# A change to a kernel

A Trainium2 kernel in raw Bass for eight cores. Each change is traced through the code before it is run; then its result is given, and at the end why.

## The inputs

From the reference program:

~~~python
kernel_name = 'mk_seq_postln_d1_jaxref_1024_b21275'
def setup_inputs(seed: int = 0):
    np.random.seed(seed)
    _w = jnp.asarray
    def _L0_attn_setup():
        import jax, jax.numpy as jnp
        import numpy as np
        B, S, D, K = (4, 4096, 1024, 64)
        key = jax.random.key(seed)
        kx, kq, kk, kv, ko = jax.random.split(key, 5)
        scale = 1.0 / np.sqrt(D)
        return {'x': jax.random.normal(kx, (B, S, D), dtype=jnp.float32), 'Wq': jax.random.uniform(kq, (K, D), dtype=jnp.float32, minval=-scale, maxval=scale), 'Wk': jax.random.uniform(kk, (K, D), dtype=jnp.float32, minval=-scale, maxval=scale), 'Wv': jax.random.uniform(kv, (K, D), dtype=jnp.float32, minval=-scale, maxval=scale), 'Wo': jax.random.uniform(ko, (D, K), dtype=jnp.float32, minval=-1.0 / np.sqrt(K), maxval=1.0 / np.sqrt(K))}
    _L0_attn_in = _L0_attn_setup()
    def _L0_ffn_setup():
        import jax, jax.numpy as jnp
        import numpy as np
        B, S, H, E, K, F = (4, 2048, 1024, 8, 512, 4096)
        key = jax.random.key(seed)
        k0, k1, k2, k3 = jax.random.split(key, 4)
        sc = lambda d: 1.0 / np.sqrt(d).astype(np.float32)
        return {'x': jax.random.normal(k0, (B, S, H), jnp.float32), 'Wg': jax.random.normal(k1, (E, H), jnp.float32) * sc(H), 'W1': jax.random.normal(k2, (E, H, F), jnp.float32) * sc(H), 'b1': jnp.zeros((E, F), jnp.float32), 'W2': jax.random.normal(k3, (E, F, H), jnp.float32) * sc(F), 'b2': jnp.zeros((E, H), jnp.float32)}
    _L0_ffn_in = _L0_ffn_setup()
    _d = {
        "L0_attn_x": _L0_attn_in["x"],
        "L0_attn_Wq": _L0_attn_in["Wq"],
        "L0_attn_Wk": _L0_attn_in["Wk"],
        "L0_attn_Wv": _L0_attn_in["Wv"],
        "L0_attn_Wo": _L0_attn_in["Wo"],
        "L0_ffn_Wg": _L0_ffn_in["Wg"],
        "L0_ffn_W1": _L0_ffn_in["W1"],
        "L0_ffn_b1": _L0_ffn_in["b1"],
        "L0_ffn_W2": _L0_ffn_in["W2"],
        "L0_ffn_b2": _L0_ffn_in["b2"],
    }
    _x0 = _d["L0_attn_x"]
    _d["L0_attn_x"] = jax.random.normal(jax.random.fold_in(jax.random.key(seed), 1), (8, 2048, 1024), dtype=_x0.dtype)
    del _x0
    return _d
~~~

## The kernel

This version passes the check below. Parts that the changes do not touch are left out, as marked.

~~~python
import numpy as np
import ml_dtypes
import concourse.bass as bass
import concourse.mybir as mybir
from concourse.bass_utils import run_bass_kernel_spmd
from contextlib import ExitStack
F32 = mybir.dt.float32
BF16 = mybir.dt.bfloat16
I32 = mybir.dt.int32
AF = mybir.ActivationFunctionType
ALU = mybir.AluOpType
IOA = bass.IndirectOffsetOnAxis
AX = mybir.AxisListType.X
S = 2048
D = 1024
HT = 8
E = 8
F = 4096
FT = 32
QD = 64
KSEL = 512
NCH = S // 128
NG = 4
NS = KSEL // 128
EPS = 1e-5
ROUNDS = 10
ROUNDS0 = 6
RING = 14
NPC = 16
T_FFN = FT + 2 * (3 + NS)
V_FFN = 2 * NS
S_ORDER = [[0, 1, 2, 3], [2, 3, 0, 1]]
AM_OFF = [0, 512, 896, 1152]
EARLY = 6
def piece_done(gi):
    e, k = divmod(gi, NPC)
    if k < 8:
        return e * T_FFN + 4 * (k + 1)
    hh, q = divmod(k - 8, 4)
    base = e * T_FFN + FT + hh * (3 + NS)
    return base + (q + 1 if q < 3 else 3 + NS)
def out_done(e, hh, i):
    return e * T_FFN + FT + hh * (3 + NS) + 3 + i + 1
def build_program():
    nc = bass.Bass("TRN2", target_bir_lowering=False)
    def din(name, shape, dt=F32):
        return nc.dram_tensor(name, shape, dt, kind="ExternalInput").ap()
# ... lines 48 to 58 left out
    cf_d = din("cf", [128, 128])
    step_d = din("step", [128, ROUNDS * 8], I32)
    step0_d = din("step0", [128, ROUNDS0 * 32], I32)
    out_d = nc.dram_tensor("out", [S, D], F32, kind="ExternalOutput").ap()
    x1acc = nc.dram_tensor("x1acc", [S, D], F32, kind="Internal").ap()
    x1bf = nc.dram_tensor("x1bf", [S, D], BF16, kind="Internal").ap()
    with ExitStack() as st_:
        def sb(name, shape, dt=F32):
            return st_.enter_context(nc.sbuf_tensor(name, shape, dt))
        def sem(name):
            return st_.enter_context(nc.semaphore(name))
# ... lines 70 to 73 left out
        outsb = sb("outsb", [128, NS, D], F32)
        pick_a = sb("pick_a", [128, NCH, 128], BF16)
        def h1T(k_):
            return big0[:, k_ * KSEL:(k_ + 1) * KSEL]
# ... lines 78 to 81 left out
        def two_slots(i):
            return ring[:, i:i + 2, :].rearrange("p s f -> p (s f)").bitcast(F32)
# ... lines 84 to 87 left out
        x2 = ring[:, 2:10, :].rearrange("p s f -> p (s f)").bitcast(F32).rearrange(
            "p (c d) -> p c d", d=D)
        xsel = [t.bitcast(F32).rearrange("p (c d) -> p c d", d=D)
                for t in (exg[:].rearrange("p s d -> p (s d)"), exT2[0][:])]
        pre_f = two_slots(6)
        wkvq_f = pre_f[:, 0:1536]
        woT_f = pre_f[0:QD, 1536:2560]
        woN_f = pre_f[:, 2560:3072].rearrange("p (k m) -> p k m", k=HT)
        part = [pre_f[:, 3072 + 128 * i:3200 + 128 * i] for i in range(2)]
        pre_b = exg[:].rearrange("p s d -> p (s d)")
        wkvq_b = pre_b[:, 0:1536].rearrange("p (k m) -> p k m", k=HT)
        KVb = pre_b[:, 1536:2048]
        Qb = [pre_b[0:QD, 2048 + 512 * i:2560 + 512 * i] for i in range(2)]
        woT_b = pre_b[0:QD, 3072:4096]
        pick_f = pick_a[:].rearrange("p c t -> p (c t)").bitcast(F32)
        exp_k = pick_f[0:QD, 0:512]
        exp_q = pick_f[0:QD, 512:1024]
        pre_g = two_slots(4)
        num_f = pre_g[0:QD + 1, 0:512]
        wg_f = pre_g[:, 512:768].rearrange("p (k e) -> p k e", k=HT)
        wg_c = pre_g[:, 768:1024].rearrange("p (k e) -> p k e", k=HT)
        mean_w = pre_g[:, 1024:1152]
        pre_h = pre_g[:, 1152:2560].bitcast(BF16)
        amb = pre_h[:, 0:1280]
        num_b = pre_h[0:QD, 1280:1792]
        kvt = pre_h[:, 1792:2312].rearrange("p (c m) -> p c m", c=4)
        sq_scr = sb("sq_scr", [128, D], BF16)
        state_f = sb("state_f", [QD, QD + 1])
        kv_b = sb("kv_b", [QD, QD + 1], BF16)
        wg_s = sb("wg_s", [128, 32])
        wg_m = sb("wg_m", [128, 32])
        gw_e = sb("gw_e", [QD + 1, 9])
        one_row = sb("one_row", [1, 512], BF16)
        kbias = sb("kbias", [1, 128], BF16)
        ones_b = sb("ones_b", [1, 128], BF16)
        deneps = sb("deneps", [128, NCH])
        rden = sb("rden", [128, NCH])
        gdr = sb("gdr", [128, NCH, E])
        lgx = sb("lgx", [128, NCH, E])
        lg = sb("lg", [128, NCH, E])
        lmax = sb("lmax", [128, NCH])
        esum = sb("esum", [128, NCH])
        erec = sb("erec", [128, NCH])
        e_sb = sb("e_sb", [128, NCH, E])
        sums = sb("sums", [128, NCH, 2])
        ssq = sb("ssq", [128, NCH])
        mean1 = sb("mean1", [128, NCH])
        msq1 = sb("msq1", [128, NCH])
        var1 = sb("var1", [128, NCH])
        ln1 = sb("ln1", [128, NCH])
        rstd1 = sb("rstd1", [128, NCH])
        nmr1 = sb("nmr1", [128, NCH])
        sm_sb = sb("sm_sb", [128, NCH, E])
        sel_a = outsb[:].rearrange("p c d -> p (c d)")
        sel_f = sel_a[:, 0:1536].rearrange("p (n m) -> p n m", m=128)
        step_s = sel_a[:, 1536:1616].bitcast(I32).rearrange("p (r k) -> p r k", k=8)
        step0_s = sel_a[:, 1616:1808].bitcast(I32).rearrange("p (r k) -> p r k", k=32)
        cand0 = sel_a[:, 1808:1840].bitcast(I32)
        kept0 = sel_a[:, 1840:1872]
        thr0 = sel_a[:, 1872:1873]
        past0 = sel_a[:, 1873:1874]
        p0 = sel_a[:, 1888:1904]
        sums0 = sel_a[:, 1904:1968]
        run0 = sel_a[:, 1968:2000]
        rank0 = sel_a[:, 2000:2032]
        slot0_i = sel_a[:, 2032:2048].bitcast(I32)
        ab0_i = sel_a[:, 2048:2080].bitcast(I32)
        cnt0 = sel_a[:, 2080:2096].bitcast(BF16)
        in0 = sel_a[:, 2096:2112].bitcast(BF16)
        ge0 = sq_scr[:, 0:512].rearrange("p (k c) -> p k c", c=NCH)
        prob, gt, eq, gt_run, eq_run, slot_t = [sel_f[:, i, :] for i in range(6)]
        gres = sel_f[:, 6, :].rearrange("p (c e) -> p c e", e=E)
        slot_i = sel_f[:, 7, :].bitcast(I32).rearrange("p (c e) -> p c e", e=E)
        ab_i = sel_f[:, 8:10, :].bitcast(I32).rearrange("p t (c e) -> p t c e", e=E)
        ge = sq_scr[:, 0:896].rearrange("p (k t) -> p k t", k=7)
        gsplit = sb("gsplit", [128, NCH, E, 3], BF16)
        cand = sb("cand", [128, 8], I32)
        cnt = sb("cnt", [128, 8], BF16)
        kept = sb("kept", [128, 8])
        thr = sb("thr", [128, 1])
        zero = sb("zero", [128, 128])
        tot = sb("tot", [128, 2], BF16)
        base = sb("base", [128, 4])
        slot_a = sb("slot_a", [128, NCH, E], BF16)
        slot_b = sb("slot_b", [128, NCH, E], BF16)
        pick_b = sb("pick_b", [128, NCH, NS], BF16)
        pay = sb("pay", [128, NCH, NS, 5], BF16)
        dg = sb("dg", [128, NS, 5])
        gsum = sb("gsum", [128, NS])
        G2 = [sb(f"G{i}", [128, NS]) for i in range(2)]
        idx2 = [sb(f"idx{i}", [128, NS], I32) for i in range(2)]
        b1f = sb("b1f", [128, E, FT])
        b2bf = sb("b2bf", [1, D], BF16)
        b2bc = sb("b2bc", [128, D], BF16)
        cb = sb("cb_s", [128, 1060], BF16)
        cf = sb("cf_s", [128, 128])
        cns = sb("cns", [128, 2])
        identb = cb[:, 0:128]
        cmask = cb[:, 128:640]
        tri_m = cmask[:, 0:128]
        ones_m = cmask[:, 128:256]
        same = cb[:, 640:768]
        before = cb[:, 768:896]
        ids_sb = cb[:, 896:928].rearrange("p (c t) -> p c t", t=2)
        iota_s = cb[:, 928:1060]
        identf = cf[:]
        C_EPS = cns[:, 0:1]
        C_NEG = cns[0:QD, 1:2]
        half_st = sb("half_st", [128, NCH, 12])
        mv = sb("mv", [128, NCH, 2])
        lnv = sb("lnv", [128, NCH])
        rstd2 = sb("rstd2", [128, NCH])
# ... lines 200 to 206 left out
        bank = [st_.enter_context(nc.psum_tensor(f"bank{i}", [128, 512], F32))
# ... lines 208 to 224 left out
        s_woN = sem("s_woN")
        s_step = sem("s_step")
        s_b1 = sem("s_b1")
        s_xn = [sem(f"s_xn{g}") for g in range(NG)]
# ... lines 229 to 269 left out
        s_x1b = sem("s_x1b")
        s_nb = sem("s_nb")
        s_x1st = [sem(f"s_x1st{g}") for g in range(NG)]
        s_probT = sem("s_probT")
        s_cnt0 = sem("s_cnt0")
# ... lines 275 to 300 left out
        s_var2 = sem("s_var2")
        s_ln2 = sem("s_ln2")
        s_rstd2 = sem("s_rstd2")
        s_shift2 = sem("s_shift2")
        s_norm2 = sem("s_norm2")
        s_ost = sem("s_ost")
        s_xsel = sem("s_xsel")
        s_fvar = sem("s_fvar")
        s_fln = sem("s_fln")
        s_frstd = sem("s_frstd")
        s_fshift = sem("s_fshift")
        s_fnorm = sem("s_fnorm")
        s_fout = sem("s_fout")
        s_vself = sem("s_vself")
        block = st_.enter_context(nc.Block())
        @block.sync
        def _(sync):
            def load_xT(g):
                if g >= 2:
                    sync.wait_ge(s_gx, g - 1)
                sync.dma_start(out=xTf[g % 2].rearrange("p k t -> p (k t)"),
                               in_=xT_d[g]).then_inc(s_xT[g], 16)
            def load_xn(g):
                sync.dma_start(
                    out=xn[g],
                    in_=x_d[512 * g:512 * (g + 1), :].rearrange("(c p) d -> p c d", p=128),
                ).then_inc(s_xn[g], 16)
            sync.dma_start(out=wg_f.rearrange("p k e -> p (k e)"),
                           in_=wg_d).then_inc(s_wg, 16)
            sync.dma_start(out=wkvq_f, in_=wkvq_d).then_inc(s_wkvq, 16)
            for h, s_half in ((0, s_xT[0]), (1, s_xTh)):
                sync.dma_start(
                    out=xTf[0][:, 4 * h:4 * h + 4, :].rearrange("p k t -> p (k t)"),
                    in_=xT_d[0, :, 2048 * h:2048 * (h + 1)]).then_inc(s_half, 16)
            sync.dma_start(out=cb[:], in_=cb_d).then_inc(s_cst, 16)
            sync.dma_start(out=woN_f.rearrange("p k m -> p (k m)"),
                           in_=woN_d).then_inc(s_woN, 16)
            load_xT(1)
            sync.dma_start(out=woT_f, in_=woT_d).then_inc(s_woT, 16)
            sync.dma_start(out=cf[:], in_=cf_d).then_inc(s_cst, 16)
            load_xn(0)
            load_xT(2)
            load_xn(1)
            load_xT(3)
            load_xn(2)
            load_xn(3)
            for g in range(NG):
                sync.wait_ge(s_norm, 4 * (g + 1))
                sync.dma_start(
                    out=x1acc[512 * g:512 * (g + 1), :].rearrange("(c p) d -> p c d", p=128),
                    in_=xn[g]).then_inc(s_x1st[g], 16)
                sync.wait_ge(s_nb, 4 * (g + 1))
                sync.dma_start(
                    out=x1bf[512 * g:512 * (g + 1), :].rearrange("(c p) d -> p c d", p=128),
                    in_=x1b[g]).then_inc(s_x1b, 16)
                if g == 1:
                    sync.wait_ge(s_x1st[0], 16)
                    sync.dma_start(out=step_s.rearrange("p r k -> p (r k)"),
                                   in_=step_d).then_inc(s_step, 16)
                    sync.dma_start(out=step0_s.rearrange("p r k -> p (r k)"),
                                   in_=step0_d).then_inc(s_step, 16)
            sync.wait_ge(s_gsc, 16 * NS * (E - 1))
            for c in range(NCH):
                if c % 2 == 0:
                    sync.wait_ge(s_tffn, piece_done((E - 1) * NPC + 2 + c // 2))
                sync.dma_start(out=x2[:, c, :],
                               in_=x1acc[128 * c:128 * (c + 1), :]).then_inc(s_x2ld[c], 16)
            for c in range(NCH):
                sync.wait_ge(s_norm2, c + 1)
                sync.dma_start(out=out_d[128 * c:128 * (c + 1), :],
                               in_=x2[:, c, :]).then_inc(s_ost, 16)
            sync.wait_ge(s_ost, 16 * NCH)
        @block.gpsimd
        def _(gpsimd):
            def wload(gi):
                e, k = divmod(gi, NPC)
                if gi >= RING:
                    gpsimd.wait_ge(s_tffn, piece_done(gi - RING))
                src = w1_d[e, k] if k < 8 else w2_d[e, (k - 8) // 4, (k - 8) % 4]
                gpsimd.dma_start(out=ring[:, gi % RING, :],
                                 in_=src).then_inc(s_wld[gi % RING], 16)
            def gathers(e):
                gpsimd.wait_ge(s_idx, e + 1)
                if e > 0:
                    gpsimd.wait_ge(s_ext, NS * e)
                for sN in range(NS):
                    gpsimd.indirect_dma_start(
                        exg[:, sN, :], None,
                        x1bf, IOA(idx2[e % 2][:, sN:sN + 1], 0),
                    ).then_inc(s_gat0[sN] if e == 0 else s_gat, 16)
            def b2load(e):
                if e > 0:
                    gpsimd.wait_ge(s_b2m, 2 * e)
                gpsimd.dma_start(out=b2bf[:], in_=b2_d[e:e + 1, :]).then_inc(s_b2p, 16)
            def scatter_adds(e):
                if e > 0:
                    gpsimd.wait_ge(s_gsc, 16 * NS * e)
                gpsimd.wait_ge(s_vffn, e * V_FFN + V_FFN)
                for sN in range(NS):
                    gpsimd.indirect_dma_start(
                        x1acc, IOA(idx2[e % 2][:, sN:sN + 1], 0),
                        outsb[:, sN, :], None,
                        compute_op=ALU.add,
                    ).then_inc(s_gsc, 16)
            gpsimd.wait_ge(s_woT, 16)
            gpsimd.tensor_copy(woT_b, woT_f).then_inc(s_woTb, 1)
            b2load(0)
            def cast_hi(g):
                gpsimd.wait_ge(s_xT[g], 16)
                gpsimd.wait_ge(s_xTc, g)
                if g >= 2:
                    gpsimd.wait_ge(s_q, g - 1)
                gpsimd.tensor_copy(xTb[g % 2][:, 4:8, :],
                                   xTf[g % 2][:, 4:8, :]).then_inc(s_xTc, 1)
            def norm(g):
                gpsimd.wait_ge(s_nmr, g + 1)
                for c in range(4 * g, 4 * g + 4):
                    gpsimd.tensor_scalar(xn[g][:, c % 4, :], xn[g][:, c % 4, :],
                                         rstd1[:, c:c + 1], nmr1[:, c:c + 1],
                                         ALU.mult, ALU.add).then_inc(s_norm, 1)
                if g < 2:
                    gpsimd.wait_ge(s_gx, 3)
                else:
                    gpsimd.wait_ge(s_q, g + 1)
                gpsimd.wait_ge(s_norm, 4 * (g + 1))
                for c in range(4):
                    gpsimd.tensor_copy(x1b[g][:, c, :], xn[g][:, c, :]).then_inc(s_nb, 1)
            cast_hi(1)
            cast_hi(2)
            cast_hi(3)
            gpsimd.wait_ge(s_xn[3], 16)
            for gi in range(4):
                wload(gi)
            norm(0)
            norm(1)
            norm(2)
            gpsimd.wait_ge(s_del, 4 * NG)
            wload(4)
            wload(5)
            norm(3)
            gpsimd.wait_ge(s_x1b, 16 * NG)
            gathers(0)
            wload(6)
            wload(7)
            for g in range(NG):
                gpsimd.wait_ge(s_x1st[g], 16)
            for gi in range(8, RING):
                wload(gi)
            for gi in range(RING, E * NPC):
                e, k = divmod(gi - RING, NPC)
                wload(gi)
                if k == 0 and e > 0:
                    scatter_adds(e - 1)
                if k == (3 if e > 0 else 6) and e + 1 < E:
                    gathers(e + 1)
                if k == 8 and e + 1 < E:
                    b2load(e + 1)
            gpsimd.wait_ge(s_ext, NS * E)
            gpsimd.wait_ge(s_gsc, 16 * NS * (E - 1))
            for sN in range(NS):
                gpsimd.indirect_dma_start(
                    xsel[sN // 2][:, sN % 2, :], None,
                    x1acc, IOA(idx2[(E - 1) % 2][:, sN:sN + 1], 0),
                ).then_inc(s_xsel, 16)
            gpsimd.wait_ge(s_ost, 16 * NCH)
            for i in range(NS):
                sN = S_ORDER[1][i]
                gpsimd.wait_ge(s_fnorm, i + 1)
                gpsimd.indirect_dma_start(
                    out_d, IOA(idx2[(E - 1) % 2][:, sN:sN + 1], 0),
                    outsb[:, sN, :], None,
                ).then_inc(s_fout, 16)
            gpsimd.wait_ge(s_fout, 16 * NS)
        @block.tensor
        def _(tensor):
            def mm_kv(g, lo, hi):
                for kt in range(lo, hi):
                    mm = tensor.matmul(bank[0][:], wkvq_b[:, kt, 0:128], xTb[g % 2][:, kt, :],
                                       start=False, stop=(kt == HT - 1))
                return mm
            def mm_q(g, lo, hi):
                for kt in range(lo, hi):
                    mm = tensor.matmul(bank[1][0:QD, :], wkvq_b[:, kt, 128:192],
                                       xTb[g % 2][:, kt, :],
                                       start=False, stop=(kt == HT - 1))
                return mm
            def bias_kv():
                tensor.matmul(bank[0][:], kbias[:], one_row[:], start=True, stop=False)
            def bias_q():
                tensor.matmul(bank[1][0:QD, :], ones_b[0:1, 0:QD], one_row[:],
                              start=True, stop=False)
            def t_kv(g):
                tensor.wait_ge(s_feat, 2 * g - 1)
                tensor.wait_ge(s_vb, g)
                if g >= 2:
                    tensor.wait_ge(s_x1p, 4 * (g - 2) + 1)
                bias_kv()
                tensor.wait_ge(s_xTb, g + 1)
                mm_kv(g, 0, 4)
                tensor.wait_ge(s_xTc, g + 1)
                mm_kv(g, 4, HT).then_inc(s_kv, 1)
            def t_q(g):
                tensor.wait_ge(s_feat, 2 * g)
                bias_q()
                mm_q(g, 0, HT).then_inc(s_q, 1)
            def t_gate(g):
                if g > 0:
                    tensor.wait_ge(s_part, g)
                    tensor.wait_ge(s_amb, 4 * g)
                for kt in range(HT):
                    for c in range(4):
                        mm = tensor.matmul(gx_ps[32 * c:32 * (c + 1), :], wg_c[:, kt, :],
                                           xTf[g % 2][:, kt, 128 * c:128 * (c + 1)],
                                           start=(kt == 0), stop=(kt == HT - 1))
                mm.then_inc(s_gx, 1)
# ... lines 516 to 548 left out
            def t_gd(g):
                if g + 1 < NG:
                    tensor.wait_ge(s_feat, 2 * g + 4)
                tensor.wait_ge(s_part, g + 1)
                tensor.transpose(xt_ps, part[g % 2], identf)
                tensor.wait_ge(s_numf, g + 1)
                for c in range(4):
                    mm = tensor.matmul(gd_ps[:, c, :], num_f[:, 128 * c:128 * (c + 1)], gw_e[:],
                                       start=True, stop=True)
                mm.then_inc(s_gd, 1)
            def t_delta(g, c, b):
                tensor.matmul(bank[b][:], num_b[:, 128 * c:128 * (c + 1)],
                              woT_b[:, 0:512], start=True, stop=True)
                tensor.matmul(bank[b + 1][:], num_b[:, 128 * c:128 * (c + 1)],
                              woT_b[:, 512:1024], start=True, stop=True).then_inc(s_del, 1)
# ... lines 564 to 611 left out
            def t_round(r):
                tensor.wait_ge(s_cnt, r + 1)
                tensor.matmul(bank[3][:, 0:8], same, cnt[:],
                              start=True, stop=True).then_inc(s_sum, 1)
            def t_base():
                tensor.wait_ge(s_tot, 1)
                tensor.matmul(bank[3][:, 0:2], before, tot[:], start=True, stop=True)
                tensor.matmul(bank[3][:, 2:4], same, tot[:],
                              start=True, stop=True).then_inc(s_base, 1)
            def t_slots():
                tensor.wait_ge(s_slot, 1)
                tensor.transpose(bank[2][:, 0:128], slot_t, identf).then_inc(s_slotT, 1)
# ... lines 624 to 633 left out
            def t_dispatch(e):
                tensor.wait_ge(s_pick, e + 1)
                for c in range(NCH):
                    mm = tensor.matmul(ps_gd, pick_a[:, c, :],
                                       pay[:, c, :, :].rearrange("p s v -> p (s v)"),
                                       start=(c == 0), stop=(c == NCH - 1))
                mm.then_inc(s_disp, 1)
            def t_exT(e, sN):
                if e == 0:
                    tensor.wait_ge(s_gat0[sN], 16)
                elif sN == 0:
                    tensor.wait_ge(s_gat, 16 * NS * e)
                if NS * e + sN >= 2:
                    tensor.wait_ge(s_exe, NS * e + sN - 1)
                for kt in range(HT):
                    mm = tensor.transpose(ps_ex[sN % 2][:, 128 * kt:128 * (kt + 1)],
                                          exg[:, sN, 128 * kt:128 * (kt + 1)], identb)
                mm.then_inc(s_ext, 1)
            def t_b2(e, hh):
                tensor.wait_ge(s_b2p, 16 * (e + 1))
                if 2 * e + hh > 0:
                    tensor.wait_ge(s_b2c, 2 * e + hh)
                tensor.matmul(bank[7][:], ones_b[:], b2bf[0:1, 512 * hh:512 * (hh + 1)],
                              start=True, stop=True).then_inc(s_b2m, 1)
            def t_last_half():
                e = E - 1
                for i in range(NS):
                    sN = S_ORDER[1][i]
                    tensor.wait_ge(s_vffn, e * V_FFN + sN + 1)
                    for q in range(4):
                        gi = e * NPC + 12 + q
                        tensor.wait_ge(s_wld[gi % RING], 16 * (gi // RING + 1))
                        for f in range(8):
                            mm = tensor.matmul(PS4[sN][:],
                                               h1T(8 * q + f)[:, 128 * sN:128 * (sN + 1)],
                                               slot[gi % RING][:, f, :],
                                               start=(q == 0 and f == 0),
                                               stop=(q == 3 and f == 7))
# ... lines 672 to 679 left out
            for e in range(E):
                AB = e * FT
                VB = e * V_FFN
                tensor.wait_ge(s_exe, NS * (e + 1))
                for g8 in range(8):
                    if g8 == 2 and 0 < e < E - 1:
                        t_dispatch(e + 1)
                    if (g8 == 3 or g8 == 5) and e > 0:
                        t_b2(e, (g8 - 3) // 2)
                    gi = e * NPC + g8
                    tensor.wait_ge(s_wld[gi % RING], 16 * (gi // RING + 1))
                    for jj in range(4):
                        kk = g8 * 4 + jj
                        if e == 0:
                            if kk % 2 == 0 and kk < 2 * (ROUNDS - 2):
                                t_round(2 + kk // 2)
                            elif kk == 17:
# ... lines 697 to 705 left out
                        for kt in range(HT):
                            mm = tensor.matmul(bank[kk % 2][:],
                                               slot[gi % RING][:, kt, 128 * jj:128 * (jj + 1)],
                                               exT2[e % 2][:, kt * KSEL:(kt + 1) * KSEL],
                                               start=(kt == 0), stop=(kt == HT - 1))
# ... lines 711 to 713 left out
                for hh in range(2):
# ... lines 715 to 717 left out
                    for q in range(4):
                        gi = e * NPC + 8 + 4 * hh + q
                        tensor.wait_ge(s_wld[gi % RING], 16 * (gi // RING + 1))
                        if hh == 0:
                            tensor.wait_ge(s_affn, AB + 8 * (q + 1))
                        for i in range(NS):
# ... lines 724 to 728 left out
                            for f in range(8):
                                mm = tensor.matmul(PS4[sN][:],
                                                   h1T(8 * q + f)[:, 128 * sN:128 * (sN + 1)],
                                                   slot[gi % RING][:, f, :],
                                                   start=(q == 0 and f == 0),
                                                   stop=(q == 3 and f == 7))
# ... lines 735 to 745 left out
        def _(vector):
            vcnt = [0]
            def vg(ins):
                ins.then_inc(s_vself, 1)
                vcnt[0] += 1
                vector.wait_ge(s_vself, vcnt[0])
            def cast_lo(g):
                vector.wait_ge(s_xT[g], 16)
                if g >= 2:
                    vector.wait_ge(s_q, g - 1)
                vector.tensor_copy(xTb[g % 2][:, 0:4, :],
                                   xTf[g % 2][:, 0:4, :]).then_inc(s_xTb, 1)
            def feats(g):
                vector.wait_ge(s_exp, 2 * g + 1)
                if g > 0:
                    vector.wait_ge(s_am, g)
                vector.scalar_tensor_tensor(KVb[0:QD, :], exp_k, 1.0, bank[0][0:QD, :],
                                            ALU.min, ALU.max).then_inc(s_feat, 1)
                vector.wait_ge(s_exp, 2 * g + 2)
                vector.scalar_tensor_tensor(Qb[g % 2], exp_q, 1.0, bank[1][0:QD, :],
                                            ALU.min, ALU.max).then_inc(s_feat, 1)
            def stats_a(g):
                cs = slice(4 * g, 4 * g + 4)
                vg(vector.tensor_tensor(mean1[:, cs], sums[:, cs, 0], sums[:, cs, 1], ALU.add))
                vg(vector.tensor_scalar_mul(mean1[:, cs], mean1[:, cs], 1.0 / D))
                vg(vector.tensor_tensor(msq1[:, cs], mean1[:, cs], mean1[:, cs], ALU.mult))
                vector.wait_ge(s_sq, 4 * g + 4)
                vector.scalar_tensor_tensor(var1[:, cs], ssq[:, cs], 1.0 / D, msq1[:, cs],
                                            ALU.mult, ALU.subtract).then_inc(s_var, 1)
# ... lines 775 to 787 left out
            def stats_c(g):
                cs = slice(4 * g, 4 * g + 4)
                vector.wait_ge(s_esm, g + 1)
                vg(vector.reduce_sum(esum[:, cs].unsqueeze(2), e_sb[:, cs, :], AX))
                vg(vector.reciprocal(erec[:, cs], esum[:, cs]))
                vector.tensor_tensor(
                    sm_sb[:, cs, :], e_sb[:, cs, :],
                    erec[:, cs].unsqueeze(2).broadcast_to((128, 4, E)),
                    ALU.mult).then_inc(s_sm, 1)
# ... lines 797 to 810 left out
            def masks(g):
                vector.wait_ge(s_am, g + 1)
                for j in range(4):
                    n = 128 * (4 - j)
                    vector.tensor_tensor(amb[:, AM_OFF[j]:AM_OFF[j] + n],
                                         am_ps[j], cmask[:, 0:n],
                                         ALU.mult).then_inc(s_amb, 1)
            def x_plus_attn(g, c, b):
                cc = 4 * g + c
                vector.wait_ge(s_del, cc + 1)
                vector.scalar_tensor_tensor(
                    xn[g][:, c, 0:512], bank[b][:], rden[:, cc:cc + 1],
                    xn[g][:, c, 0:512], ALU.mult, ALU.add,
                    accum_out=sums[:, cc, 0:1])
                vector.scalar_tensor_tensor(
                    xn[g][:, c, 512:1024], bank[b + 1][:], rden[:, cc:cc + 1],
                    xn[g][:, c, 512:1024], ALU.mult, ALU.add,
                    accum_out=sums[:, cc, 1:2]).then_inc(s_x1p, 1)
# ... lines 829 to 886 left out
                if e > 0:
                    vector.wait_ge(s_disp, e)
                vector.tensor_tensor(
                    pick_a[:],
                    slot_a[:, :, e].unsqueeze(2).broadcast_to((128, NCH, 128)),
                    iota_s[:, 0:128].unsqueeze(1).broadcast_to((128, NCH, 128)),
                    ALU.is_equal)
                vg(vector.tensor_tensor(
                    pick_b[:],
                    slot_b[:, :, e].unsqueeze(2).broadcast_to((128, NCH, NS)),
                    iota_s[:, 128:128 + NS].unsqueeze(1).broadcast_to((128, NCH, NS)),
                    ALU.is_equal))
                vector.tensor_tensor(
                    pay[:, :, :, 0:2],
                    pick_b[:].unsqueeze(3).broadcast_to((128, NCH, NS, 2)),
                    ids_sb.unsqueeze(2).broadcast_to((128, NCH, NS, 2)),
                    ALU.mult)
                vector.tensor_tensor(
                    pay[:, :, :, 2:5],
                    pick_b[:].unsqueeze(3).broadcast_to((128, NCH, NS, 3)),
                    gsplit[:, :, e, :].unsqueeze(2).broadcast_to((128, NCH, NS, 3)),
                    ALU.mult).then_inc(s_pick, 1)
            def slots_of(e):
                if e >= 2:
                    vector.wait_ge(s_gsc, 16 * NS * (e - 1))
                vector.wait_ge(s_disp, e + 1)
                vg(vector.tensor_copy(dg[:].rearrange("p s v -> p (s v)"), ps_gd))
                vector.scalar_tensor_tensor(idx2[e % 2][:], dg[:, :, 1], 128.0,
                                            dg[:, :, 0], ALU.mult,
                                            ALU.add).then_inc(s_idx, 1)
                vg(vector.tensor_tensor(gsum[:], dg[:, :, 2], dg[:, :, 3], ALU.add))
                vg(vector.tensor_tensor(G2[e % 2][:], gsum[:], dg[:, :, 4], ALU.add))
            def b2_fill(e):
                vector.wait_ge(s_b2c, 2 * e + 2)
                for sN in range(NS):
                    vector.tensor_scalar(outsb[:, sN, :], b2bc[:], G2[e % 2][:, sN:sN + 1],
                                         None, ALU.mult).then_inc(s_b2v, 1)
            def b2_copy(e):
                for hh in range(2):
                    hs = slice(512 * hh, 512 * (hh + 1))
                    vector.wait_ge(s_b2m, 2 * e + hh + 1)
                    vector.tensor_copy(b2bc[:, hs], bank[7][:]).then_inc(s_b2c, 1)
            def gate_part(r):
                if r == 0:
                    vg(vector.tensor_copy(gsplit[:, :, :, 0], sm_sb[:]))
                elif r == 1:
                    vg(vector.tensor_tensor(gres, sm_sb[:], gsplit[:, :, :, 0], ALU.subtract))
                elif r == 2:
                    vg(vector.tensor_copy(gsplit[:, :, :, 1], gres))
                elif r == 3:
                    vg(vector.tensor_tensor(gsplit[:, :, :, 2], gres, gsplit[:, :, :, 1],
                                            ALU.subtract))
            def first_slots():
                vector.wait_ge(s_sm, NG)
                vector.wait_ge(s_step, 32)
                vg(vector.tensor_copy(p0, sm_sb[:, :, 0]))
                vg(vector.memset(thr0, 0.0))
                for r in range(ROUNDS0):
                    vg(vector.tensor_tensor(cand0, thr0.bitcast(I32).broadcast_to((128, 32)),
                                            step0_s[:, r, :], ALU.bitwise_or))
                    vg(vector.tensor_tensor(
                        ge0, p0.unsqueeze(1).broadcast_to((128, 32, NCH)),
                        cand0.bitcast(F32).unsqueeze(2).broadcast_to((128, 32, NCH)),
                        ALU.is_ge))
                    with nc.allow_low_precision(reason="counts up to 16 are exact in bf16"):
                        vector.reduce_sum(cnt0.unsqueeze(2), ge0, AX).then_inc(s_cnt0, 1)
                    gate_part(r)
                    vector.wait_ge(s_sum0, r + 1)
                    vg(vector.scalar_tensor_tensor(kept0, bank[3][:, 0:32], float(KSEL),
                                                   cand0.bitcast(F32),
                                                   ALU.is_ge, ALU.mult))
                    vg(vector.reduce_max(thr0, kept0, AX))
                vector.tensor_scalar(in0[:, 0:NCH], p0, thr0, None, ALU.is_gt)
                vector.tensor_scalar(in0[:, NCH:2 * NCH], p0, thr0, None,
                                     ALU.is_equal).then_inc(s_in0, 1)
                vector.wait_ge(s_rank0, 1)
                vg(vector.tensor_copy(sums0, bank[3][:, 0:64]))
                vector.tensor_tensor_scan(run0[:, 0:16], sums0[:, 32:48], zero[:, 0:16], 0.0,
                                          ALU.add, ALU.add)
                vg(vector.tensor_tensor_scan(run0[:, 16:32], sums0[:, 48:64], zero[:, 0:16], 0.0,
                                             ALU.add, ALU.add))
                vector.tensor_scalar_add(past0, run0[:, 15:16], -4097.0)
                vg(vector.tensor_tensor(rank0, run0, sums0[:, 32:64], ALU.subtract))
                vg(vector.tensor_tensor(rank0, rank0, sums0[:, 0:32], ALU.add))
                vector.wait_ge(s_in0, 1)
                vector.scalar_tensor_tensor(run0[:, 0:16], rank0[:, 0:16], -4097.0,
                                            in0[:, 0:16], ALU.add, ALU.mult)
                vg(vector.scalar_tensor_tensor(run0[:, 16:32], rank0[:, 16:32], past0,
                                               in0[:, 16:32], ALU.add, ALU.mult))
                vg(vector.scalar_tensor_tensor(slot0_i, run0[:, 0:16], 4096.0, run0[:, 16:32],
                                               ALU.add, ALU.add))
                vector.tensor_single_scalar(ab0_i[:, 0:16], slot0_i, 127, ALU.bitwise_and)
                vg(vector.tensor_single_scalar(ab0_i[:, 16:32], slot0_i, 7,
                                               ALU.arith_shift_right))
                vector.tensor_copy(slot_a[:, :, 0], ab0_i[:, 0:16])
                vg(vector.tensor_copy(slot_b[:, :, 0], ab0_i[:, 16:32]))
            def all_slots():
                vector.wait_ge(s_probT, 1)
                vg(vector.tensor_copy(prob, bank[2][:, 0:128]))
                for r in range(ROUNDS):
                    vg(vector.tensor_tensor(cand[:],
                                            thr[:].bitcast(I32).broadcast_to((128, 8)),
                                            step_s[:, r, :], ALU.bitwise_or))
                    with nc.allow_low_precision(reason="counts up to 128 are exact in bf16"):
                        for k in range(1, 8):
                            ins = vector.tensor_scalar(ge[:, k - 1, :], prob,
                                                       cand[:, k:k + 1].bitcast(F32), None,
                                                       ALU.is_ge, ALU.add,
                                                       accum_out=cnt[:, k:k + 1])
                    ins.then_inc(s_cnt, 1)
                    vector.wait_ge(s_sum, r + 1)
# ... lines 998 to 1019 left out
                                            ALU.add, ALU.add).then_inc(s_slot, 1)
                vector.wait_ge(s_slotT, 1)
                vg(vector.tensor_copy(slot_i.rearrange("p c e -> p (c e)"),
                                      bank[2][:, 0:128]))
                vector.tensor_single_scalar(ab_i[:, 0, :, :], slot_i, 127, ALU.bitwise_and)
                vg(vector.tensor_single_scalar(ab_i[:, 1, :, :], slot_i, 7,
                                               ALU.arith_shift_right))
                vector.tensor_copy(slot_a[:], ab_i[:, 0, :, :])
                vg(vector.tensor_copy(slot_b[:], ab_i[:, 1, :, :]))
            first_slots()
            picks(0)
            slots_of(0)
            b2_copy(0)
            all_slots()
            for e in range(E - 1):
                picks(e + 1)
                if e > 0:
                    b2_copy(e)
                slots_of(e + 1)
                if e > 0:
                    vector.wait_ge(s_gsc, 16 * NS * e)
                else:
                    for g in range(NG):
                        vector.wait_ge(s_x1st[g], 16)
                b2_fill(e)
                vector.wait_ge(s_b2v, NS * (e + 1))
                for hh in range(2):
                    for i in range(NS):
                        sN = S_ORDER[hh][i]
                        hs = slice(512 * hh, 512 * (hh + 1))
                        vector.wait_ge(s_tffn, out_done(e, hh, i))
                        vector.scalar_tensor_tensor(outsb[:, sN, hs], PS4[sN][:],
                                                    G2[e % 2][:, sN:sN + 1], outsb[:, sN, hs],
                                                    ALU.mult, ALU.add).then_inc(s_vffn, 1)
            def stats2(c):
                vector.wait_ge(s_x2ld[c], 16)
                vector.bn_stats(half_st[:, c, 0:6], x2[:, c, 0:512])
                vg(vector.bn_stats(half_st[:, c, 6:12], x2[:, c, 512:1024]))
                vector.bn_aggr(mv[:, c, :], half_st[:, c, :]).then_inc(s_var2, 1)
            def shift_of(c):
                vector.wait_ge(s_rstd2, c + 1)
                vector.scalar_tensor_tensor(shift2[:, c:c + 1], mv[:, c, 0:1], -1.0,
                                            rstd2[:, c:c + 1], ALU.mult,
                                            ALU.mult).then_inc(s_shift2, 1)
            def last_half(hh, i):
                e = E - 1
                sN = S_ORDER[hh][i]
                hs = slice(512 * hh, 512 * (hh + 1))
                vector.wait_ge(s_tffn, out_done(e, hh, i))
                vector.scalar_tensor_tensor(outsb[:, sN, hs], PS4[sN][:],
                                            G2[e % 2][:, sN:sN + 1],
                                            xsel[sN // 2][:, sN % 2, hs],
                                            ALU.mult, ALU.add).then_inc(s_vffn, 1)
                vector.wait_ge(s_vffn, e * V_FFN + NS * hh + i + 1)
                vg(vector.bn_stats(fin_st[:, sN, 6 * hh:6 * hh + 6], outsb[:, sN, hs]))
            EARLY_CH = 2
            b2_copy(E - 1)
            vector.wait_ge(s_xsel, 16 * NS)
            vector.wait_ge(s_b2c, 2 * E)
            for sN in range(NS):
                xs = xsel[sN // 2][:, sN % 2, :]
                vector.scalar_tensor_tensor(xs, b2bc[:], G2[(E - 1) % 2][:, sN:sN + 1], xs,
                                            ALU.mult, ALU.add).then_inc(s_b2v, 1)
            stats2(0)
            for c in range(EARLY_CH):
                stats2(c + 1)
                shift_of(c)
            vector.wait_ge(s_b2v, NS * E)
            for i in range(NS):
                last_half(0, i)
            def fin_var(i):
                sN = S_ORDER[1][i]
                last_half(1, i)
                vector.bn_aggr(fin_mv[:, sN, :], fin_st[:, sN, :]).then_inc(s_fvar, 1)
            for c in range(EARLY_CH, NCH):
                if c + 1 < NCH:
                    stats2(c + 1)
                shift_of(c)
                if c in (10, 13):
                    fin_var((c - 10) // 3)
            def fin_shift_of(i):
                sN = S_ORDER[1][i]
                vector.wait_ge(s_frstd, i + 1)
                vector.scalar_tensor_tensor(fin_shift[:, sN:sN + 1], fin_mv[:, sN, 0:1], -1.0,
                                            fin_rstd[:, sN:sN + 1], ALU.mult,
                                            ALU.mult).then_inc(s_fshift, 1)
            fin_shift_of(0)
            fin_shift_of(1)
            fin_var(2)
            fin_shift_of(2)
            fin_var(3)
            fin_shift_of(3)
        @block.scalar
        def _(scalar):
            scalar.dma_start(out=b1f[:].rearrange("p e f -> p (e f)"),
                             in_=b1_d).then_inc(s_b1, 16)
            def exp_kv(g):
                scalar.wait_ge(s_kv, g + 1)
                if g > 0:
                    scalar.wait_ge(s_feat, 2 * g)
                scalar.activation(exp_k, bank[0][0:QD, :], AF.Exp,
                                  bias=C_NEG).then_inc(s_exp, 1)
                if g > 0:
                    scalar.wait_ge(s_am, g)
                scalar.activation(KVb[QD:128, :], bank[0][QD:128, :],
                                  AF.Copy).then_inc(s_vb, 1)
            def exp_of_q(g):
                scalar.wait_ge(s_q, g + 1)
                scalar.activation(exp_q, bank[1][0:QD, :], AF.Exp,
                                  bias=C_NEG).then_inc(s_exp, 1)
            def parts(g):
                scalar.wait_ge(s_gx, g + 1)
                if g >= 2:
                    scalar.wait_ge(s_gd, g - 1)
                scalar.activation(part[g % 2], gx_ps, AF.Copy).then_inc(s_part, 1)
            def squares(g, c):
                cc = 4 * g + c
                scalar.wait_ge(s_x1p, cc + 1)
                if cc > 0:
                    scalar.wait_ge(s_sq, cc)
                scalar.activation(sq_scr[:], xn[g][:, c, :], AF.Square,
                                  accum_out=ssq[:, cc:cc + 1]).then_inc(s_sq, 1)
            def rstd_of_x1(g):
                cs = slice(4 * g, 4 * g + 4)
                scalar.wait_ge(s_var, g + 1)
                scalar.activation(ln1[:, cs], var1[:, cs], AF.Ln,
                                  bias=C_EPS).then_inc(s_ln, 1)
                scalar.wait_ge(s_ln, g + 1)
                scalar.activation(rstd1[:, cs], ln1[:, cs], AF.Exp,
                                  scale=-0.5).then_inc(s_rstd, 1)
            def e_soft(g):
                cs = slice(4 * g, 4 * g + 4)
                scalar.wait_ge(s_lgm, g + 1)
                scalar.activation(e_sb[:, cs, :], lg[:, cs, :], AF.Exp).then_inc(s_esm, 1)
            scalar.wait_ge(s_init, 1)
            exp_kv(0)
            exp_of_q(0)
            parts(0)
            for g in range(NG):
                scalar.wait_ge(s_kvt, g + 1)
                if g > 0:
                    scalar.wait_ge(s_st, g)
                scalar.activation(kvt[:, :, 0:128],
                                  kvt_ps.rearrange("p (c m) -> p c m", c=4),
                                  AF.Copy).then_inc(s_kvts, 1)
                if g == 0:
                    exp_kv(1)
                    exp_of_q(1)
                    parts(1)
                else:
# ... lines 1170 to 1190 left out
            def a_exT(e):
                for sN in range(NS):
                    scalar.wait_ge(s_ext, NS * e + sN + 1)
                    scalar.activation(
                        exT2[e % 2][:].rearrange("p (k s) -> p k s", k=HT)[
                            :, :, 128 * sN:128 * (sN + 1)],
                        ps_ex[sN % 2].rearrange("p (k s) -> p k s", k=HT),
                        AF.Copy).then_inc(s_exe, 1)
# ... lines 1199 to 1207 left out
            def rstd_of(c):
                scalar.wait_ge(s_var2, c + 1)
                scalar.activation(lnv[:, c:c + 1], mv[:, c, 1:2], AF.Ln,
                                  bias=C_EPS).then_inc(s_ln2, 1)
                scalar.wait_ge(s_ln2, c + 1)
                scalar.activation(rstd2[:, c:c + 1], lnv[:, c:c + 1], AF.Exp,
                                  scale=-0.5).then_inc(s_rstd2, 1)
# ... lines 1215 to 1222 left out
            def fin_rstd_of(i):
                sN = S_ORDER[1][i]
                scalar.wait_ge(s_fvar, i + 1)
                scalar.activation(fin_ln[:, sN:sN + 1], fin_mv[:, sN, 1:2], AF.Ln,
                                  bias=C_EPS).then_inc(s_fln, 1)
                scalar.wait_ge(s_fln, i + 1)
                scalar.activation(fin_rstd[:, sN:sN + 1], fin_ln[:, sN:sN + 1], AF.Exp,
                                  scale=-0.5).then_inc(s_frstd, 1)
# ... lines 1231 to 1238 left out
def _consts():
# ... lines 1240 to 1244 left out
    before = same & (i[:, None] // E < i[None, :] // E)
    t = i[:, None] + 128 * np.arange(NCH)[None, :]
    ids = np.stack([t % 128, t // 128], axis=-1).reshape(128, NCH * 2)
    iota = np.tile(np.concatenate([i, np.arange(NS)])[None, :], (128, 1))
    cb = np.concatenate([np.eye(128), cmask, same, before, ids, iota], axis=1).astype(bf)
    cf = np.eye(128).astype(np.float32)
    step = np.arange(8)[None, :] << (27 - 3 * np.arange(ROUNDS))[:, None]
    step = np.tile(step.reshape(1, 8 * ROUNDS), (128, 1)).astype(np.int32)
    step0 = np.arange(32)[None, :] << (25 - 5 * np.arange(ROUNDS0))[:, None]
    step0 = np.tile(step0.reshape(1, 32 * ROUNDS0), (128, 1)).astype(np.int32)
    return dict(cb=cb, cf=cf, step=step, step0=step0)
def _rows_by_tile(w):
    n, m = w.shape
    return np.ascontiguousarray(
        w.reshape(n // 128, 128, m).transpose(1, 0, 2)).reshape(128, -1)
def _w1_tiles(w1):
    w = np.asarray(w1).reshape(E, 8, 128, 8, 512)
    return np.ascontiguousarray(w.transpose(0, 3, 2, 1, 4)).reshape(E, 8, 128, 4096)
def _w2_tiles(w2):
    w = np.asarray(w2).reshape(E, 4, 8, 128, 2, 512)
    return np.ascontiguousarray(w.transpose(0, 4, 1, 3, 2, 5)).reshape(E, 2, 4, 128, 4096)
def kernel(L0_attn_x, L0_attn_Wq, L0_attn_Wk, L0_attn_Wv, L0_attn_Wo,
           L0_ffn_Wg, L0_ffn_W1, L0_ffn_b1, L0_ffn_W2, L0_ffn_b2):
    x = np.asarray(L0_attn_x)
    B = x.shape[0]
# ... lines 1270 to 1293 left out
~~~

## The check

Each version is built for the chip and then run in the instruction-level simulator with its race detector on. The run must end, and the outputs must be finite and agree with the reference within bounds. A version can fail by a data race, a semaphore race, a deadlock, NaN or inf, wrong values, a read of memory that it has not written, or a refusal by the build. The simulator fills memory that was never written with NaN and refuses most reads of bytes that still belong to an earlier tile.

## Change 1, to the kernel above

~~~diff
--- before.py
+++ after.py
@@ -140,8 +140,8 @@
         sm_sb = sb("sm_sb", [128, NCH, E])
         sel_a = outsb[:].rearrange("p c d -> p (c d)")
         sel_f = sel_a[:, 0:1536].rearrange("p (n m) -> p n m", m=128)
-        step_s = sel_a[:, 1536:1616].bitcast(I32).rearrange("p (r k) -> p r k", k=8)
-        step0_s = sel_a[:, 1616:1808].bitcast(I32).rearrange("p (r k) -> p r k", k=32)
+        step_s = sb("step_s", [128, ROUNDS, 8], I32)
+        step0_s = pre_f[:, 3328:3520].bitcast(I32).rearrange("p (r k) -> p r k", k=32)
         cand0 = sel_a[:, 1808:1840].bitcast(I32)
         kept0 = sel_a[:, 1840:1872]
         thr0 = sel_a[:, 1872:1873]
@@ -353,13 +353,8 @@
                 sync.dma_start(
                     out=x1bf[512 * g:512 * (g + 1), :].rearrange("(c p) d -> p c d", p=128),
                     in_=x1b[g]).then_inc(s_x1b, 16)
-                if g == 1:
-                    sync.wait_ge(s_x1st[0], 16)
-                    sync.dma_start(out=step_s.rearrange("p r k -> p (r k)"),
-                                   in_=step_d).then_inc(s_step, 16)
-                    sync.dma_start(out=step0_s.rearrange("p r k -> p (r k)"),
-                                   in_=step0_d).then_inc(s_step, 16)
             sync.wait_ge(s_gsc, 16 * NS * (E - 1))
+            sync.wait_ge(s_xsel, 16 * NS)
             for c in range(NCH):
                 if c % 2 == 0:
                     sync.wait_ge(s_tffn, piece_done((E - 1) * NPC + 2 + c // 2))
@@ -448,9 +443,9 @@
                 wload(gi)
             for gi in range(RING, E * NPC):
                 e, k = divmod(gi - RING, NPC)
-                wload(gi)
                 if k == 0 and e > 0:
                     scatter_adds(e - 1)
+                wload(gi)
                 if k == (3 if e > 0 else 6) and e + 1 < E:
                     gathers(e + 1)
                 if k == 8 and e + 1 < E:
@@ -939,6 +934,8 @@
             def first_slots():
                 vector.wait_ge(s_sm, NG)
                 vector.wait_ge(s_step, 32)
+                vector.wait_ge(s_x1st[0], 16)
+                vector.wait_ge(s_nb, 4)
                 vg(vector.tensor_copy(p0, sm_sb[:, :, 0]))
                 vg(vector.memset(thr0, 0.0))
                 for r in range(ROUNDS0):
@@ -1072,7 +1069,6 @@
                                             ALU.mult, ALU.add).then_inc(s_vffn, 1)
                 vector.wait_ge(s_vffn, e * V_FFN + NS * hh + i + 1)
                 vg(vector.bn_stats(fin_st[:, sN, 6 * hh:6 * hh + 6], outsb[:, sN, hs]))
-            EARLY_CH = 2
             b2_copy(E - 1)
             vector.wait_ge(s_xsel, 16 * NS)
             vector.wait_ge(s_b2c, 2 * E)
@@ -1080,10 +1076,6 @@
                 xs = xsel[sN // 2][:, sN % 2, :]
                 vector.scalar_tensor_tensor(xs, b2bc[:], G2[(E - 1) % 2][:, sN:sN + 1], xs,
                                             ALU.mult, ALU.add).then_inc(s_b2v, 1)
-            stats2(0)
-            for c in range(EARLY_CH):
-                stats2(c + 1)
-                shift_of(c)
             vector.wait_ge(s_b2v, NS * E)
             for i in range(NS):
                 last_half(0, i)
@@ -1091,7 +1083,8 @@
                 sN = S_ORDER[1][i]
                 last_half(1, i)
                 vector.bn_aggr(fin_mv[:, sN, :], fin_st[:, sN, :]).then_inc(s_fvar, 1)
-            for c in range(EARLY_CH, NCH):
+            stats2(0)
+            for c in range(NCH):
                 if c + 1 < NCH:
                     stats2(c + 1)
                 shift_of(c)
@@ -1111,6 +1104,10 @@
             fin_shift_of(3)
         @block.scalar
         def _(scalar):
+            scalar.dma_start(out=step_s[:].rearrange("p r k -> p (r k)"),
+                             in_=step_d).then_inc(s_step, 16)
+            scalar.dma_start(out=step0_s.rearrange("p r k -> p (r k)"),
+                             in_=step0_d).then_inc(s_step, 16)
             scalar.dma_start(out=b1f[:].rearrange("p e f -> p (e f)"),
                              in_=b1_d).then_inc(s_b1, 16)
             def exp_kv(g):
~~~

### Trace

1. Hunks in order.
 - `step_s` becomes its own int32 tensor [128,10,8]. `step0_s` moves from `outsb` to `pre_f[:, 3328:3520]`.
 - Sync loses both step loads, with their wait on `s_x1st[0]`, and gains `s_xsel` >= 64 before the `x2` loads.
 - GpSimd runs `scatter_adds(e - 1)` ahead of the `wload(gi)` at k == 0.
 - `first_slots` gains waits on `s_x1st[0]` >= 16 and `s_nb` >= 4.
 - `EARLY_CH` and its block go. `stats2(0)` and the loop from c = 0 follow `last_half(0, i)`.
 - The scalar queue issues both step loads first, each adding 16 to `s_step`.

2. Does `step0_s` overlap anything live? `pre_f` is ring slots 6 and 7, 4096 fp32 columns. Its named slices are 0:1536, 1536:2560, 2560:3072 and the two parts at 3072:3200 and 3200:3328. 3328:3520 starts where the parts end, and 192 = 6*32 matches ROUNDS0*32. The load is the first scalar instruction, and the printed early loads into `pre_f` write only the other columns.

3. When is `step0_s` overwritten? Columns 2048:4096 are slot 7, so `wload(7)` does it. On GpSimd `gathers(0)` stands before it and runs `wait_ge(s_idx, 1)`. That increment is in `slots_of(0)`, after `first_slots` on Vector. All six reads of `step0_s[:, r, :]` are inside `vg(...)`, which waits for each to complete. The last, r = 5, is therefore finished before `s_idx` reaches 1, and `wload(7)` is ordered after it.

4. Who writes the tables before they are read? Two scalar DMAs bring `s_step` to 32, and Vector waits for exactly 32. The Trainium skill's page on DMA says that an intermediate count proves nothing and only the full one does; with two DMAs, 32 needs both in full. `all_slots` reads `step_s[:, r, :]` later on the same engine. Its unprinted part need not be guessed at for that.

5. What did the removed sync wait protect? `p0`, `thr0`, `cand0` and `sel_f` lie in `outsb`. The old wait on `s_x1st[0]` before loading into `outsb` indicates that `xn[0]` shares it; the defining line is left out. Through `s_step`, Vector also inherited `s_norm` >= 8 and `s_nb` >= 8. Now it waits directly.
 - The store of `xn[0]` reads it: closed by `s_x1st[0]` >= 16.
 - The bf16 copies of `xn[0]` read it: the first four `s_nb` increments are norm(0)'s, so 4 closes them.
 - Scalar squares read it: they precede norm(0) through `s_var` and the statistics, and `stats_a` waits on `s_sq`.

 Does anything still need group 1's ordering? `first_slots` otherwise writes `sq_scr`, `gsplit`, `slot_a` and `slot_b`. `sq_scr` is free once Vector's `stats_a(3)` has seen `s_sq` >= 16. `b2_fill(0)` keeps its waits on all four `s_x1st`. Nothing printed is uncovered.

6. Can those waits hang? `s_x1st[0]` needs norm(0), then sync's store; norm(0) needs `s_nmr` 1 from Vector work before `first_slots`. `s_nb` 4 needs `s_gx` 3 and norm(0). Neither needs `first_slots`. Scalar issues its loads with no wait before them.

7. Can the scatter move hang? For gi = 30, (e, k) = (1, 0): `scatter_adds(0)` waits `s_vffn` >= 8, and then `wload(30)` waits for `piece_done(16)` = 46 + 4 = 50. Does reaching 8 need piece 30? Expert 0's matmuls use pieces 0 to 15, already issued. `slots_of(1)` needs dispatch 1, `b2_fill(0)` the first bias, and no gather behind this point is needed: `gathers(1)` was issued at k = 6 of e = 0.
 Middle trip e = 4, gi = 78: `s_vffn` >= 32 needs expert 3 (pieces up to 63), `gathers(4)` issued at e = 3, k = 3, and scatter 2, which `slots_of(4)` awaits and which was issued at e = 3, k = 0.
 Last, gi = 126, e = 7: `s_vffn` >= 56 needs pieces up to 111. Piece 126 is k = 14 of expert 7. No cycle.
 Its data order holds: outsb is read after `s_vffn`, and accumulating DMAs stay separated by `s_gsc`. The later weight load keeps its own `s_tffn` wait.

8. Does sync's `s_xsel` wait close a cycle? The `xsel` gathers follow all weight loads and need `s_ext` 32 and `s_gsc` 448. None of these needs an `x2` load. GpSimd waits on `s_ost` only after issuing the gathers. Sync then keeps its per-slot `s_tffn` waits, so ring reuse is unchanged.

9. Does the Vector tail stay complete? `stats2(0)` then c + 1 for c = 0..14 gives chunks 0 to 15 once each, and `shift_of` runs 0 to 15. `fin_var` still falls at c = 10 and 13. Could `last_half(0, i)` need a `stats2` result? It waits on `s_tffn`, which needs expert 7's activations. Scalar's feed-forward and final calls are partly left out; the printed `rstd_of` definition follows the place where expert work would stand, but the call order is unseen. On printed lines no cycle appears. `EARLY_CH` has no remaining use in the printed tail.

10. Is there room? Bytes per partition:
 - ring 14*8192 = 114688, `big0` 32768, `exT2` 16384, `exg` 8192, `outsb` 16384, `pick_a` 4096: 192512, with the four unprinted sizes inferred from their views.
 - `sq_scr` through `sm_sb`: 7722, giving 200234.
 - `gsplit` through `idx2`: 2824, giving 203058.
 - `b1f`, `b2bf`, `b2bc`: 5120; `cb`, `cf`, `cns`: 2640, giving 210818.
 - `half_st`, `mv`, `lnv`, `rstd2`: 1024, giving 211842.
 - Names in unprinted lines, sized from use: `shift2` 64, with `fin_*` as views of `e_sb` adding none, giving 211906.

 Adding 320 gives 212226, against about 212,800. The gap is about 600 bytes, and rounding each tensor to 32 bytes would take roughly 320 of them. It fits, narrowly, subject to the unseen sizes.

11. Operand legality: the loads are same-type int32 copies on a hardware DMA queue. The bitwise OR takes int32 SBUF inputs on matching partitions as before, and column 3328 is 4-byte aligned.

12. Weighing: no race or cycle follows from the printed lines. The riskiest new access is `step0_s` in slot 7, closed by `wait_ge(s_idx, e + 1)` in `gathers(0)` ahead of `wload(7)`. The reuse of `outsb` is closed by the two new waits. Residual doubt is the narrow SBUF total and the unseen scalar order. The forecast is a pass.

Verdict before the run: it passes the check (chance of passing: 85 in 100).

### Result

The version passed the check. It also gave the right result on a Trainium2 chip.

## Why change 1 passed

A near version failed with a data race:

~~~text
RaceCondition: Single-core race (core 0)
WRITE(outsb) without proper synchronization with prior op READ(outsb) which is Pool instruction #19, but this WRITE is only synchronized with Pool instructions through #17.
Prior Instruction I-167 :  PL TensorCopy out=[dt.bfloat16@big0_set+1024:[[16384, 128], [1, 1024]]] in=[dt.float32@outsb_set+1024:[[4096, 128], [1, 1024]]]  update:S[s_nb]++1
Current Instruction I-6442 : DVE TensorCopy out=[dt.float32@outsb_set+1888:[[4096, 128], [1, 16]]] in=[dt.float32@sm_sb_set:[[128, 128], [8, 16]]]  update:S[s_vself]++1
~~~

From that version to this one:

~~~diff
--- before.py
+++ after.py
@@ -936,4 +936,5 @@
                 vector.wait_ge(s_step, 32)
                 vector.wait_ge(s_x1st[0], 16)
+                vector.wait_ge(s_nb, 4)
                 vg(vector.tensor_copy(p0, sm_sb[:, :, 0]))
                 vg(vector.memset(thr0, 0.0))
~~~

`p0` and other scratch of `first_slots` lie in `outsb`, and so does `xn[0]`: the message shows a Pool TensorCopy reading `outsb_set+1024` and the Vector copy `vector.tensor_copy(p0, sm_sb[:, :, 0])` writing `outsb_set+1888`. In the kernel before the change, Vector learned that `xn[0]` was finished with through the step loads. Sync had passed `wait_ge(s_nb, 4 * (g + 1))` for g = 1, a count of 8, and `wait_ge(s_x1st[0], 16)` before it issued them, and Vector waits for `s_step` at 32.

The change moves those loads to the front of the scalar queue, so `s_step` no longer implies anything about `xn[0]`. Two direct waits replace it. `s_x1st[0]` >= 16 covers sync's fp32 store; it does not cover the bf16 copies in `norm(0)`, which run after `s_norm` reaches 4, beside that store.

The near version had only the store wait. Its message says that the write was ordered through Pool #17 while the read is #19, a TensorCopy that increments `s_nb`. The added `vector.wait_ge(s_nb, 4)` closes it: `norm(0)` issues four such copies and a count of 4 includes each one, since `norm(1)` comes later on Pool and waits for `s_norm` at 8 before its own copies.

The trace in hindsight. The forecast was right. Step 5 decided it: it listed the store and the bf16 copies as separate readers of `xn[0]` and gave each its own wait. The message confirms what that step inferred from an omitted definition, that `outsb` holds the source of those copies. One detail of step 2 is off, without effect: the `step0_s` load is the second scalar instruction, behind the `step_s` load. Step 9 left Scalar's final call order open and step 10 used sizes inferred for unprinted tensors; the pass, with the correct chip run, settles that the build had space and that the run ended.

To carry over. When a load whose semaphore also carried ordering for a reused buffer is moved earlier, list every reader of the old contents, including a cast on another engine beside the store, and find a wait for each.
